# A change to a kernel

A Trainium2 kernel in raw Bass. Each change is traced through the code before it is run; then its result is given, and at the end why.

## The inputs

From the reference program:

~~~python
kernel_name = 'mk_prb_d2_jaxref_r8_631ba5'
~~~

The reference program's inputs, by name, type and shape:

~~~text
L0_attn_x: float32 [2, 1024, 128]
L0_attn_Wq: float32 [128, 128]
L0_attn_bq: float32 [128]
L0_attn_Wk: float32 [128, 128]
L0_attn_bk: float32 [128]
L0_attn_Wv: float32 [128, 128]
L0_attn_bv: float32 [128]
L0_attn_Wo: float32 [128, 128]
L0_attn_bo: float32 [128]
L0_ffn_Wr: float32 [8, 128]
L0_ffn_W1: float32 [8, 128, 512]
L0_ffn_b1: float32 [8, 512]
L0_ffn_W2: float32 [8, 512, 128]
L0_ffn_b2: float32 [8, 128]
L1_attn_Wq: float32 [1024, 128]
L1_attn_Wk: float32 [256, 128]
L1_attn_Wv: float32 [256, 128]
L1_attn_Wo: float32 [128, 1024]
L1_ffn_W_in: float32 [2040, 128]
L1_ffn_b_in: float32 [2040]
L1_ffn_W_out: float32 [128, 2040]
~~~

## The kernel

This version passes the check below. Parts that the changes do not touch are left out, as marked.

~~~python
import math
from contextlib import ExitStack
import numpy as np
import concourse.bass as bass
from concourse import mybir
ALU = mybir.AluOpType
ACT = mybir.ActivationFunctionType
AX = mybir.AxisListType
F32 = mybir.dt.float32
BF16 = mybir.dt.bfloat16
P = 128
B, S, D = 2, 1024, 128
NT = B * S // P
TB = S // P
CH = 512
# ... lines 16 to 19 left out
SHIFT0 = 64
NSH = 3
# ... lines 22 to 26 left out
VW1 = DH1 + 1
# ... lines 28 to 34 left out
class Chain:
    def __init__(self, eng, sem, start=0):
        self.eng, self.sem, self.start, self.n = eng, sem, start, 0
    def __call__(self, ins):
        ins.then_inc(self.sem, 1)
        self.n += 1
        self.eng.wait_ge(self.sem, self.start + self.n)
def is_at(n, value):
    return isinstance(n, int) and n == value
def wait(eng, sem, value):
    if not (isinstance(value, int) and value <= 0):
        eng.wait_ge(sem, value)
# ... lines 47 to 49 left out
    def sb(self, name, shape, dt=F32):
        return self.ctx.enter_context(self.nc.sbuf_tensor(f"{self.stage}_{name}", shape, dt))
    def ps(self, name, shape, dt=F32):
        return self.ctx.enter_context(self.nc.psum_tensor(f"{self.stage}_{name}", shape, dt))
    def sem(self, name):
        return self.ctx.enter_context(self.nc.semaphore(f"{self.stage}_{name}"))
def norm_rows(dve, chain, src, dst, stats, mv, rs, t1, var_ready, root_ready):
    for t in range(NT):
        last = dve.bn_stats(stats[:, t, :], src[:, t, :])
    chain(last)
    for t in range(NT):
        last = dve.bn_aggr(mv[:, t, :], stats[:, t, :])
# ... lines 62 to 73 left out
def project_layer0(nc, g):
    with ExitStack() as ctx:
# ... lines 76 to 91 left out
        ps_t = r.ps("ps_t", [P, 2, CH])
# ... lines 93 to 101 left out
        v_ready, v_kept, r_ready = r.sem("v_ready"), r.sem("v_kept"), r.sem("r_ready")
# ... lines 103 to 105 left out
        with nc.Block() as block:
            @block.sync
            def _(sp):
# ... lines 109 to 119 left out
                for w, order in enumerate(((0, 1, 0, 1, 2, 0), (0, 0, 1, 1, 0, 2))):
                    for b in range(B):
                        for s, part in enumerate(order):
                            sp.dma_start(g.d_stack0[w, b, :, s * DH0:(s + 1) * DH0, :],
                                         parts[:, w, part, b * S:(b + 1) * S]).then_inc(saved, 16)
                sp.wait_ge(saved, 16 * 2 * B * 6)
            @block.vector
            def _(dve):
                dve.memset(g.ones[:, :], 1.0).then_inc(ones_ready, 1)
# ... lines 129 to 145 left out
                for t in range(NT):
                    dve.wait_ge(v_ready, t + 1)
# ... lines 148 to 152 left out
            def _(act):
                act.wait_ge(var_ready, 1)
                act.activation(rs[:, 1, :], rs[:, 0, :], ACT.Sqrt).then_inc(root_ready, 1)
                for c in range(NCQ):
                    act.wait_ge(turned, c + 1)
                    act.activation(g.xnT[:, c * CH:(c + 1) * CH], ps_t[:, c % 2, :], ACT.Copy).then_inc(xnT_ready, 1)
# ... lines 159 to 173 left out
            def _(pe):
                pe.wait_ge(w_in, 16 * 12)
                for t in range(NT):
# ... lines 177 to 179 left out
                    last = pe.transpose(ps_t[:, (t // 4) % 2, (t % 4) * P:(t % 4 + 1) * P], xn[:, t, :], g.ident[:, :])
                    if t % 4 == 3:
                        last.then_inc(turned, 1)
# ... lines 183 to 190 left out
                for t in range(NT):
# ... lines 192 to 195 left out
                    pe.matmul(ps_v[:, t % 2, 0:P], g.ones[0:1, :], bv[0:1, :], start=False, stop=True).then_inc(v_ready, 1)
                for t in range(NT):
                    last = pe.matmul(ps_r[:, t, :], g.xnT[:, t * P:(t + 1) * P], wr[:, :], start=True, stop=True)
                last.then_inc(r_ready, 1)
def attend_layer0(nc, g):
    with ExitStack() as ctx:
        r = Room(nc, ctx, "a0")
        NQ = 4
        GR = 4
        GW = P // GR
        q = r.sb("q", [P, NQ, S], BF16)
# ... lines 207 to 212 stand in the diff
        shift = r.sb("shift", [P, 2, TB, NSH], BF16)
        PW = sum(S - j * P for j in range(TB))
        PO = [sum(S - a * P for a in range(j)) for j in range(TB)]
        prob = r.sb("prob", [P, 2, PW])
        oT = r.sb("oT", [P, S])
        osum = r.sb("osum", [P, TB, VW0])
        rec = r.sb("rec", [P, TB])
        ps_row = r.ps("ps_row", [P, 2, CH])
        ps_col = r.ps("ps_col", [P, 2, S])
        ps_out = r.ps("ps_out", [P, S])
        qk_in = [r.sem(f"qk_in{i}") for i in range(NQ)]
        blank, v_ready = r.sem("blank"), r.sem("v_ready")
        row_ready, row_read = r.sem("row_ready"), r.sem("row_read")
        shift_ready, step = r.sem("shift_ready"), r.sem("step")
# ... lines 227 to 232 stand in the diff
        NU = len(UNITS)
        CU = TB + 1
        STEPS = 4
        assert NU % 2 == 0 and CU % 2 == 1 and NH % NQ == 0
        def row_base(n):
            if is_at(n, 0):
                return NU
            if is_at(n, NH):
                return row_base(NH - 1) + 2
# ... lines 242 to 250 left out
        with nc.Block() as block:
            @block.sync
            def _(sp):
# ... lines 254 to 257 left out
                sp.wait_ge(blank, 2)
                for h in range(NQ):
                    load(h, h)
                with sp.Fori(1, NH // NQ) as i:
                    for h in range(NQ):
                        sp.wait_ge(col_ready, i * (NQ * CU) + (h - NQ + 1) * CU)
                        load(i * NQ + h, h)
            @block.gpsimd
            def _(pool):
                def values(n, p, first=False):
                    if not first:
# ... lines 269 to 280 stand in the diff
                    i, c = UNITS[u]
                    width = min(CH, (i + 1) * P - c * CH)
# ... lines 283 to 291 stand in the diff
                    last.then_inc(row_ready, 1)
                def pv(n, p, x):
                    bank = 0 if x == 1 else 1
                    if x == 0:
                        pe.wait_ge(v_ready, n + 1)
                        wait(pe, out_read, n)
                        pe.wait_ge(col_read, n * CU + (GR + 1))
                    if x == 2:
                        pe.wait_ge(col_read, n * CU + CU)
# ... lines 301 to 304 left out
                    for a in range(GR):
                        j = a if x < 2 else a + GR
                        lo, hi = max(j * P, bank * CH), (bank + 1) * CH
# ... lines 308 to 312 left out
                def section(n, i4, h):
                    p = h % 2
                    rows = not (is_at(n, NH - 1) or is_at(n, NH))
                    ahead = iter(range(NU if rows else 0))
                    def rows_ahead(count):
                        for u in [u for _, u in zip(range(count), ahead)]:
                            nh = (h + 1) % NQ
                            row_unit(n + 1, i4 + (h + 1) // NQ, nh, row_base(n) + u, u)
                    if not is_at(n, NH):
                        wait(pe, col_read, n * CU - 1)
# ... lines 323 to 326 left out
                        m.then_inc(col_ready, 1)
                    rows_ahead(2)
                    for j in range(TB):
                        if not is_at(n, NH):
                            wait(pe, col_read, n * CU + j)
                            if j == 0:
                                pe.wait_ge(col_read, n * CU + 1)
                            buf = (p + j + 1) % 2
                            n_q = S - j * P
                            for c in range(0, n_q, CH):
                                w = min(CH, n_q - c)
                                m = pe.matmul(ps_col[:, buf, c:c + w], k[:, h, j * P:(j + 1) * P],
                                              q[:, h, j * P + c:j * P + c + w], start=True, stop=True)
                                if c == 0:
# ... lines 341 to 347 stand in the diff
                    if not is_at(n, 0):
                        pe.wait_ge(out_read, n)
                        base = row_base(n) + (NU if rows else 0)
                        for x in range(2):
                            pe.wait_ge(row_read, base + (x - 1))
                            for i in range(4):
                                m = pe.transpose(ps_row[:, x, i * P:(i + 1) * P],
                                                 oT[:, (4 * x + i) * P:(4 * x + i + 1) * P], g.ident[:, :])
                            m.then_inc(row_ready, 1)
                pe.wait_ge(blank, 4)
# ... lines 358 to 361 left out
            def _(act):
                def section(n, i4, h):
                    p = h % 2
                    if not is_at(n, NH):
                        act.wait_ge(col_ready, n * CU + 1)
                        act.activation(q[SHIFT0:SHIFT0 + NSH, h, :], ps_col[0:NSH, p, :], ACT.Copy).then_inc(col_read, 1)
                    for j in range(TB):
                        if not is_at(n, NH):
                            act.wait_ge(col_ready, n * CU + (j + 2))
                            if j == 0:
                                wait(act, pv_done, n - 1)
                            act.activation(prob[:, p, PO[j]:PO[j] + S - j * P], ps_col[:, (p + j + 1) % 2, 0:S - j * P],
                                           ACT.Exp, scale=SCALE).then_inc(col_read, 1)
                        if j == 5 and not is_at(n, 0):
                            act.wait_ge(pv_done, n)
                            if not is_at(n, 1):
                                act.wait_ge(row_ready, row_base(n - 1) + (2 if is_at(n, NH) else NU + 2))
# ... lines 379 to 381 left out
            def _(dve):
                def peaks(n, p, base):
                    chain = Chain(dve, step, n * STEPS)
                    for u, (i, c) in enumerate(UNITS):
                        width = min(CH, (i + 1) * P - c * CH)
# ... lines 387 to 391 left out
                    wait(dve, col_ready, n * CU - (2 * CU - 1))
# ... lines 393 to 398 left out
                def keep(n, base):
                    wait(dve, kept, n)
                    for x in range(2):
                        dve.wait_ge(row_ready, base + (x + 1))
                        grouped = ps_row[:, x, :].rearrange("p (i a w) -> p i w a", a=GR, w=GW)[:, :, 0:VW0, :]
                        dve.tensor_reduce(osum[:, 4 * x:4 * x + 4, :], grouped, AX.X, ALU.add).then_inc(row_read, 1)
# ... lines 405 to 412 left out
                def section(n, i4, h):
                    rows = not (is_at(n, NH - 1) or is_at(n, NH))
# ... lines 415 to 418 left out
                set_up = Chain(dve, blank)
                dve.memset(q[:, :, :], 0.0)
                dve.memset(top[:, :, :], -3.0e38)
# ... lines 422 to 427 stand in the diff
def run_experts(nc, g):
    with ExitStack() as ctx:
        r = Room(nc, ctx, "ex")
# ... lines 431 to 444 left out
        with nc.Block() as block:
            @block.sync
            def _(sp):
# ... lines 448 to 453 left out
            def _(pe):
                pe.wait_ge(w_in, 48)
                def second(c, e, first):
# ... lines 457 to 479 left out
            def _(act):
                act.wait_ge(exp_in, 1)
                act.activation(pr[:, :, :], ta[:, :, :], ACT.Exp).then_inc(exp_out, 1)
# ... lines 483 to 496 left out
            def _(dve):
# ... lines 498 to 535 left out
def project_layer1(nc, g):
    with ExitStack() as ctx:
# ... lines 538 to 560 left out
        NQB = AHEAD + 2
        short = r.sb("short", [P, NQB, CH], BF16)
        keys = r.sb("keys", [P, B, KV1, TB, 2 * DH1 + 1], BF16)
        second = r.sb("second", [P, B, KV1, TB, P], BF16)
        kmean = r.sb("kmean", [P, B, KV1, TB], BF16)
        first = r.sb("first", [P, B, H1 // 2, TB, H1], BF16)
# ... lines 567 to 581 left out
        v_ready, v_kept = r.sem("v_ready"), r.sem("v_kept")
        q_ready, rot_a, rot_b, full_ready = r.sem("q_ready"), r.sem("rot_a"), r.sem("rot_b"), r.sem("full_ready")
        k_turned, k_kept, blank = r.sem("k_turned"), r.sem("k_kept"), r.sem("blank")
# ... lines 585 to 598 left out
        NU = len(UNITS)
# ... lines 600 to 602 left out
        with nc.Block() as block:
            @block.sync
            def _(sp):
# ... lines 606 to 624 left out
            def _(pe):
                pe.wait_ge(w_in, 16 * 10)
                def turn(t):
                    if t >= 2:
                        pe.wait_ge(oT_ready, 2 * (t - 1))
                    pe.transpose(ps_a[:, t % 2, 0:P], g.o0[:, t // TB, t % TB, :], g.ident[:, :])
                    pe.transpose(ps_a[0:NE, t % 2, P:2 * P], g.comb[:, t, :], g.ident[:, :]).then_inc(turned, 1)
# ... lines 632 to 688 left out
                def gather(u):
# ... lines 690 to 695 left out
                    for a in range(4):
                        last = pe.matmul(ps_b[0:H1, 1, a * P:(a + 1) * P], first[:, b, m, half * 4 + a, :],
# ... lines 698 to 735 left out
            def _(dve):
# ... lines 737 to 779 left out
                last = Chain(dve, done)
# ... lines 781 to 794 left out
            def _(pool):
                def add(v):
# ... lines 797 to 809 left out
                def place_means(b, n):
                    means = kmean[:, b, n, :].rearrange("p (m i h) -> p m i h", m=1, h=1).broadcast_to([P, 2, TB, H1])
                    mine = own[:, 2 * n:2 * n + 2, :].rearrange("p m (i h) -> p m i h", i=1).broadcast_to([P, 2, TB, H1])
                    pool.tensor_tensor(first[:, b, 2 * n:2 * n + 2, :, :], means, mine, ALU.mult).then_inc(first_ready, 1)
# ... lines 814 to 823 left out
            def _(act):
# ... lines 825 to 852 left out
                def shorten(u):
# ... lines 854 to 856 left out
                    act.activation(short[:, u % NQB, :], full[:, (NK + u) % NBUF, :], ACT.Copy).then_inc(short_ready, 1)
# ... lines 858 to 863 left out
                act.wait_ge(blank, 1)
# ... lines 865 to 878 left out
def attend_layer1(nc, g):
    with ExitStack() as ctx:
        r = Room(nc, ctx, "a1")
        NH = B * H1
# ... lines 883 to 886 left out
        NSC = 4
        AIM = AIM1
        STEADY = 16.0
# ... lines 890 to 906 stand in the diff
        below = r.sb("below", [P, PW])
        spare = r.sb("spare", [P, S])
        trash = r.sb("trash", [P, 2, S], BF16)
        kT = r.sb("kT", [P, 2, CH])
        v = r.sb("v", [P, 2, TB, VW1])
        oT = r.sb("oT", [P, S])
        wo = r.sb("wo", [VW1, H1, P + 1])
        short = r.sb("short", [P, PW], BF16)
        maskq = r.sb("maskq", [P, P], BF16)
        minus = r.sb("minus", [P, P], BF16)
# ... lines 917 to 942 left out
        verdict = r.sb("verdict", [P, TB + 1])
        flag = r.sb("flag", [1, TB + 1], mybir.dt.int32)
        again = r.sb("again", [P, ROUNDS, 8])
        thr = r.sb("thr", [P, TB])
        cutoff = r.sb("cutoff", [P, 2, TB])
        rec = r.sb("rec", [P, TB])
# ... lines 949 to 955 stand in the diff
        table_in, blank = r.sem("table_in"), r.sem("blank")
        s_ready, s_kept, step = r.sem("s_ready"), r.sem("s_kept"), r.sem("step")
        seeded, tallied, moved = r.sem("seeded"), r.sem("tallied"), r.sem("moved")
        found_ready, kinds, marked = r.sem("found_ready"), r.sem("kinds"), r.sem("marked")
        verdict_ready, flag_back, redo = r.sem("verdict_ready"), r.sem("flag_back"), r.sem("redo")
        cutoff_ready, gated = r.sem("cutoff_ready"), r.sem("gated")
        t_ready, t_read, pv_done = r.sem("t_ready"), r.sem("t_read"), r.sem("pv_done")
        oT_ready, proj_ready, x_kept, out_done = r.sem("oT_ready"), r.sem("proj_ready"), r.sem("x_kept"), r.sem("out_done")
        tick = r.sem("tick")
        def parts_of(n):
            if not isinstance(n, int):
                return True, True, True, True, True
            return n + 1 < NH, 0 <= n < NH, 1 <= n <= NH, 2 <= n <= NH + 1, 3 <= n <= NH + 2
# ... lines 969 to 976 left out
        def columns(h, i):
            return sc[:, h % NSC, OFF[i]:OFF[i] + (i + 1) * P]
# ... lines 979 to 981 left out
        with nc.Block() as block:
            @block.sync
            def _(sp):
# ... lines 985 to 1004 left out
                with sp.Fori(1, NH // 2 - 1) as i:
                    for p in range(2):
                        sp.wait_ge(s_ready, (i * 2 + p + 1) * TB)
                        load(i * 2 + 2 + p, p)
                        sp.wait_ge(pv_done, (i * 2 + p - 1) * TU)
                        load_v(i * 2 + p, p)
                for p in range(2):
                    sp.wait_ge(pv_done, (NH - 3 + p) * TU)
# ... lines 1013 to 1019 left out
            def _(pe):
                def scores(n, i2, p, j):
                    i = TILE[j]
                    if j == 0:
                        pe.wait_ge(qk_in[p], i2 * 32 + 32)
                    wait(pe, s_kept, n * TB + (j - 1))
                    width = (i + 1) * P
                    for c in range(0, width, CH):
                        w = min(CH, width - c)
                        pe.matmul(ps_s[:, j % 2, c:c + w], q[:, p, i * P:width], k[:, p, c:c + w],
                                  start=True, stop=True)
# ... lines 1031 to 1058 stand in the diff
                    if t == 0:
                        pe.wait_ge(oT_ready, n * 2 + 2)
                    if t == 6:
                        pe.wait_ge(x_kept, n * TB + 3)
                    weights = wo.rearrange("p h w -> p (h w)")[:, bass.ds((n % H1) * (P + 1), P + 1)]
# ... lines 1064 to 1077 stand in the diff
                    if ahead:
                        scores(n + 1, i2, p1, 2)
                    if leaving:
                        for t in range(6):
                            project(n - 3, t)
                    if ahead:
                        scores(n + 1, i2, p1, 3)
# ... lines 1085 to 1102 stand in the diff
            @block.gpsimd
            def _(pool):
                def seed(n, p):
                    pool.tensor_copy(search[:, p, 0:3, :], g.search.rearrange("p n k i -> p n (k i)")[
                        :, bass.ds(n, 1), 0:3 * TB].rearrange("p n (k i) -> p (n k) i", i=TB)).then_inc(seeded, 1)
                def section(n, i4, h):
                    ahead, _, sorting, _, _ = parts_of(n)
                    if sorting:
                        pool.sem_clear(tick)
                        wait(pool, marked, (n - 1) * EARLY)
# ... lines 1113 to 1115 left out
                        for j in range(EARLY):
# ... lines 1117 to 1121 left out
                            pool.wait_ge(kinds, (n - 1) * EARLY + (j + 1))
                            pool.tensor_tensor(lows(i), columns(h - 1, i), lows(i), ALU.mult).then_inc(marked, 1)
# ... lines 1124 to 1127 left out
            def _(act):
                def count(n, h, c, s):
# ... lines 1130 to 1137 left out
                    u = c * TB + s
                    wait(act, tallied, n * NTAL + (u - 1))
                    act.activation(trash[:, u % 2, 0:(i + 1) * P], columns(h, i), ACT.Sign,
# ... lines 1141 to 1158 stand in the diff
                    for x in range(2):
# ... lines 1160 to 1190 stand in the diff
            def _(dve):
                def section(n, i4, h):
                    ahead, counting, sorting, gating, leaving = parts_of(n)
                    p, p1 = h % 2, (h + 1) % 2
# ... lines 1195 to 1197 left out
                    def did(ins):
                        ins.then_inc(step, 1)
                        made[0] += 1
                        return made[0]
# ... lines 1202 to 1221 left out
                    def mark(i):
                        lane[i] = did(dve.scalar_tensor_tensor(lows(i), columns(hs, i), found[:, i:i + 1], columns(hs, i),
                                                               ALU.is_le, ALU.mult))
                    def sort(i, stage):
                        buf = lows(i)
                        if stage == 0 and i >= TB - EARLY:
                            dve.wait_ge(marked, (n - 1) * EARLY + (TB - i))
                            here()
                        else:
                            after(lane[i])
                        if stage == 0:
                            m = dve.max(sorted_[:, i, 0:8], buf)
                        elif stage == 1:
                            m = dve.match_replace(buf, sorted_[:, i, 0:8], buf, -3.0e38)
                        else:
                            m = dve.max(sorted_[:, i, 8:16], buf)
                        lane[i] = did(m)
                    def keep_scores(j):
                        i = TILE[j]
                        if j == 0:
                            wait(dve, t_ready, (n - 2) * TU)
                        wait(dve, s_kept, (n + 1) * TB + j)
                        dve.wait_ge(s_ready, (n + 1) * TB + (j + 1))
                        shift = g.search.rearrange("p n k i -> p n (k i)")[:, bass.ds(n + 1, 1), 3 * TB + i:3 * TB + i + 1]
                        dve.tensor_scalar(columns(h + 1, i), ps_s[:, j % 2, 0:(i + 1) * P],
                                          shift.rearrange("p n i -> p (n i)"), None, ALU.subtract, ALU.max,
                                          accum_out=peak[:, (h + 1) % NSC, i:i + 1]).then_inc(s_kept, 1)
                    def flags():
                        dve.wait_ge(flag_back, n - 1)
                        return did(dve.tensor_scalar(flag[:, TB:TB + 1], ps_flag[:, TB:TB + 1], float(TB * P), None, ALU.add))
                    def do_again(i):
                        w = (i + 1) * P
                        dve.sem_clear(redo)
                        chain = Chain(dve, redo)
                        src = columns(hg, i)
                        chain(dve.max(again[:, 0, :], src))
# ... lines 1258 to 1263 left out
                        chain(dve.tensor_scalar(columns(hg, i), columns(hg, i), top, None, ALU.subtract))
                    def judge(number):
                        after(number)
                        any_bad = dve.value_load(flag[0:1, TB:TB + 1], min_val=0, max_val=8 * TB * P)
                        with dve.If(any_bad > 0):
                            dve.sem_clear(redo)
                            Chain(dve, redo)(dve.tensor_scalar(flag[:, 0:TB], ps_flag[:, 0:TB], float(P), None, ALU.add))
                            do_again(0)
                            for i in range(1, TB):
                                is_bad = dve.value_load(flag[0:1, i:i + 1], min_val=0, max_val=8 * P)
                                with dve.If(is_bad > 0):
                                    do_again(i)
                    def cut_off():
                        dve.scalar_tensor_tensor(cutoff[:, p, :], thr[:, :], STEEP, ceiling[:, :],
                                                 ALU.mult, ALU.min).then_inc(cutoff_ready, 1)
                    def shares(x):
                        lo, hi = ((0, 3), (3, 6), (6, 8))[x]
                        dve.wait_ge(proj_ready, (n - 3) * TB + hi)
                        here()
                        after(did(dve.reciprocal(rec[:, lo:hi], projected[PROJ[lo][0]][:, 0:hi - lo, P])))
                    def leave(x):
                        lo, hi = ((0, 3), (3, 6), (6, 8))[x]
                        out = g.x.rearrange("p (b t) d -> p b (t d)", b=B)
                        for t in range(lo, hi):
                            bank, a = PROJ[t]
                            xs = out[:, bass.ds((n - 3) // H1, 1), t * P:(t + 1) * P].rearrange("p b d -> p (b d)")
                            dve.scalar_tensor_tensor(xs, projected[bank][:, a, 0:P], rec[:, t:t + 1], xs, ALU.mult,
                                                     ALU.add).then_inc(x_kept, 1)
# ... lines 1292 to 1295 left out
                    if is_at(n, -1):
# ... lines 1297 to 1299 left out
                        dve.sem_inc(blank, 3)
                        dve.wait_ge(table_in, 16 * 7)
                        after(did(dve.tensor_scalar(wide_aim[:, :], wide[:, :], AIM, None, ALU.add)))
                    def first_move():
# ... lines 1304 to 1313 left out
                        dve.scalar_tensor_tensor(trials[:, p, 1, :], fac[:, :], -4.0 * AIM, base[:, p, :],
                                                 ALU.mult, ALU.add).then_inc(moved, 1)
# ... lines 1316 to 1319 left out
                    def second_move():
# ... lines 1321 to 1341 left out
                        number = did(dve.tensor_tensor(fac[:, :], fac[:, :], num[:, :], ALU.mult))
                        yield
                        after(number)
                        dve.scalar_tensor_tensor(trials[:, p, 2, :], fac[:, :], 8.0 * STEADY, trials[:, p, 1, :],
                                                 ALU.mult, ALU.add).then_inc(moved, 1)
                    first = first_move() if counting else iter(())
                    second = second_move() if counting else iter(())
# ... lines 1349 to 1444 stand in the diff
                        did(dve.tensor_scalar(bad[:, 0, :], peak[:, hs % NSC, :], FAR, None, ALU.is_ge))
                        after(made[0])
                        number = did(dve.tensor_reduce(thr[:, :], picked[:, :, :], AX.X, ALU.add))
                        did(dve.scalar_tensor_tensor(bad[:, 1, :], peak[:, hs % NSC, :], -FAR, bad[:, 0, :],
                                                     ALU.is_le, ALU.add))
                        after(made[0])
                        after(did(dve.scalar_tensor_tensor(bad[:, 2, :], thr[:, :], 0.0, hits[:, :],
                                                           ALU.is_le, ALU.subtract)))
                        after(did(dve.tensor_tensor(bad[:, 3, :], bad[:, 2, :], limit[:, :], ALU.min)))
                        after(did(dve.tensor_tensor(verdict[:, 0:TB], bad[:, 3, :], bad[:, 1, :], ALU.add)))
                        dve.tensor_reduce(verdict[:, TB:TB + 1], verdict[:, 0:TB], AX.X, ALU.add).then_inc(verdict_ready, 1)
# ... lines 1456 to 1458 left out
                dve.wait_ge(x_kept, NH * TB)
def walk_trees(nc, g):
    with ExitStack() as ctx:
# ... lines 1462 to 1472 left out
        ps_t = r.ps("ps_t", [P, 2, CH])
# ... lines 1474 to 1476 left out
        masked, t_ready, t_read, f_ready, f_read = (r.sem("masked"), r.sem("t_ready"), r.sem("t_read"), r.sem("f_ready"),
# ... lines 1478 to 1482 left out
        with nc.Block() as block:
            @block.sync
            def _(sp):
# ... lines 1486 to 1490 left out
            def _(pool):
# ... lines 1492 to 1501 left out
            def _(pe):
# ... lines 1503 to 1513 left out
                def outputs(t, p, first):
# ... lines 1515 to 1517 left out
                    def turn(x):
                        if not (first and p == 0 and x < 2):
                            pe.wait_ge(t_read, t * NCK + (x - 1))
                        for c in range(4 * x, min(4 * x + 4, NCH)):
                            w = P if c < NCH - 1 else LASTW
                            m = pe.transpose(ps_t[0:w, x % 2, (c % 4) * P:(c % 4 + 1) * P],
                                             act_v[:, p, c * P:c * P + w], g.ident[:, :])
                        m.then_inc(t_ready, 1)
# ... lines 1526 to 1546 left out
            def _(act):
# ... lines 1548 to 1573 left out
            def _(dve):
# ... lines 1575 to 1581 left out
                def walk(t, p):
# ... lines 1583 to 1588 left out
                    for d in range(DEPTH):
                        lo, nx = 2 ** d - 1, 2 ** (d + 1) - 1
# ... lines 1591 to 1601 left out
                def add(t):
# ... lines 1603 to 1623 left out
        g.ident = r.sb("ident", [P, P])
# ... lines 1625 to 1627 left out
        g.ones = r.sb("ones", [P, P])
# ... lines 1629 to 1684 left out
    for _ in range(60):
# ... lines 1686 to 1726 left out
~~~

## The check

Each version is built for the chip and then run in the instruction-level simulator with its race detector on. The run must end, and the outputs must be finite and agree with the reference within bounds. A version can fail by a data race, a semaphore race, a deadlock, NaN or inf, wrong values, a read of memory that it has not written, or a refusal by the build. The simulator fills memory that was never written with NaN and refuses most reads of bytes that still belong to an earlier tile.

## Change 1, to the kernel above

~~~diff
--- before.py
+++ after.py
@@ -207,6 +207,7 @@
         k = r.sb("k", [P, NQ, S], BF16)
         v = r.sb("v", [P, 2, TB, GW])
         nil = r.sb("nil", [P, CH], BF16)
+        none = r.sb("none", [P, S], BF16)
         top = r.sb("top", [P, TB, 2])
         peak = r.sb("peak", [P, TB])
         left = r.sb("left", [P, TB])
@@ -227,6 +228,7 @@
         col_ready, col_read = r.sem("col_ready"), r.sem("col_read")
         pv_done, out_read = r.sem("pv_done"), r.sem("out_read")
         rec_ready, kept = r.sem("rec_ready"), r.sem("kept")
+        cleared = r.sem("cleared")
         NH = B * H0
         SCALE = float(1.0 / (8.0 ** 0.5))
         UNITS = [(i, c) for i in range(TB) for c in range((i * P) // CH + 1)]
@@ -269,12 +271,23 @@
                         pool.wait_ge(pv_done, n - 1)
                     src = g.v0.rearrange("p n j w -> p n (j w)")[:, bass.ds(n, 1), :]
                     pool.tensor_copy(v[:, p, :, 0:VW0], src.rearrange("p o (j w) -> p (o j) w", w=VW0)).then_inc(v_ready, 1)
-                pool.wait_ge(blank, 3)
+                def clear(n, h):
+                    pool.wait_ge(v_ready, n + 2)
+                    pool.wait_ge(col_ready, n * CU + CU)
+                    pool.tensor_tensor(q[SHIFT0:SHIFT0 + NSH, h, :], none[SHIFT0:SHIFT0 + NSH, :],
+                                       none[SHIFT0:SHIFT0 + NSH, :], ALU.add).then_inc(cleared, 1)
+                    pool.wait_ge(cleared, n + 1)
+                pool.wait_ge(blank, 4)
                 values(0, 0, True)
                 values(1, 1, True)
-                with pool.Fori(1, NH // 2) as i:
-                    values(i * 2, 0)
-                    values(i * 2 + 1, 1)
+                clear(0, 0)
+                values(2, 0)
+                clear(1, 1)
+                values(3, 1)
+                with pool.Fori(1, NH // NQ) as i:
+                    for h in range(NQ):
+                        clear(i * NQ + (h - 2), (h + 2) % NQ)
+                        values(i * NQ + h, h % 2)
             @block.tensor
             def _(pe):
                 def row_unit(n, i4, h, unit, u):
@@ -283,9 +296,10 @@
                     diag = (i + 1) * P <= (c + 1) * CH
                     if u == 0:
                         pe.wait_ge(qk_in[h], i4 * 32 + 32)
+                        wait(pe, cleared, i4 * NQ + (h - NQ + 1))
                     wait(pe, row_read, unit - 1)
-                    last = pe.matmul(ps_row[:, u % 2, 0:width], q[0:SHIFT0, h, i * P:(i + 1) * P],
-                                     k[0:SHIFT0, h, c * CH:c * CH + width], start=True, stop=True)
+                    last = pe.matmul(ps_row[:, u % 2, 0:width], q[:, h, i * P:(i + 1) * P],
+                                     k[:, h, c * CH:c * CH + width], start=True, stop=True)
                     if diag:
                         last = pe.matmul(ps_row[:, u % 2, width - P:width], g.identb[:, :], g.maskq[:, :],
                                          start=False, stop=True, skip_group_check=True)
@@ -341,7 +355,7 @@
                                     m = pe.matmul(ps_col[:, buf, 0:P], g.identb[:, :], g.maskk[:, :],
                                                   start=False, stop=True, skip_group_check=True)
                             m.then_inc(col_ready, 1)
-                        rows_ahead(2 if j in (0, 2) else 1)
+                        rows_ahead(2)
                         if j in (0, 2, 4) and not is_at(n, 0):
                             pv(n - 1, 1 - p, j // 2)
                     rows_ahead(NU)
@@ -422,6 +436,7 @@
                 set_up(dve.memset(k[:, :, :], 0.0))
                 set_up(dve.memset(k[SHIFT0:SHIFT0 + NSH, :, :], 1.0))
                 set_up(dve.memset(v[:, :, :, :], 0.0))
+                dve.memset(none[:, :], 0.0)
                 set_up(dve.memset(nil[:, :], 0.0))
                 peaks(0, 0, 0)
                 heads(dve, section)
@@ -890,17 +905,19 @@
         LESS = 2 * TOPK - 0.25
         STEEP = 2.0 ** 60
         FAR = 80.0
-        EARLY = 2
+        EARLY = 3
         PW = sum((i + 1) * P for i in range(TB))
         OFF = [sum((a + 1) * P for a in range(i)) for i in range(TB)]
         TILE = [TB - 1 - j for j in range(TB)]
         HALF = TB // 2
-        CHUNKS = [(c, max(c, lo), lo + HALF) for lo in (HALF, 0) for c in range(lo + HALF)]
+        CHUNKS = ([((0, 0, 4),), ((1, 1, 4), (3, 3, 4))] + [((c, HALF, TB),) for c in range(5)]
+                  + [((5, 5, 8), (7, 7, 8)), ((6, 6, 8), (2, 2, 4))])
+        NARROW = 2
+        LAST = (2, 6)
+        GATES = [0, 1, 2, 3, 7, 6, 5, 4]
         TU = len(CHUNKS)
-        EARLY_CHUNKS = 2 * HALF
         NTAL = COUNTS * TB
         PROJ = [(t // 3, t % 3) for t in range(6)] + [(0, 0), (0, 1)]
-        assert TU % 2 == 0
         q = r.sb("q", [P, 2, S])
         k = r.sb("k", [P, 2, S])
         sc = r.sb("sc", [P, NSC, PW])
@@ -949,7 +966,7 @@
         ps_s = r.ps("ps_s", [P, 2, S])
         ps_t = r.ps("ps_t", [P, 2, CH])
         ps_o = r.ps("ps_o", [P, 2, CH])
-        ps_flag = ps_t[0:1, 0, 0:TB + 1]
+        ps_flag = ps_s[0:1, 1, S - 16:S - 16 + TB + 1]
         projected = [ps_o[:, x, 0:3 * (P + 1)].rearrange("p (t w) -> p t w", w=P + 1) for x in range(2)]
         qk_in = [r.sem(f"qk_in{i}") for i in range(2)]
         v_in = [r.sem(f"v_in{i}") for i in range(2)]
@@ -1031,28 +1048,33 @@
                     m = pe.matmul(ps_s[:, j % 2, width - P:width], g.identb[:, :], maskq[:, :],
                                   start=False, stop=True, skip_group_check=True)
                     m.then_inc(s_ready, 1)
-                def turn(n, h, x):
-                    c, lo, hi = CHUNKS[x]
+                def turn(n, h, u, x):
                     if x == 0:
                         pe.wait_ge(gated, n * TB + HALF)
-                    if x == EARLY_CHUNKS:
+                    if x == NARROW:
                         pe.wait_ge(gated, n * TB + TB)
                     wait(pe, t_read, n * TU + (x - 1))
-                    for a in range(hi - lo):
-                        i, out = lo + a, ps_t[:, x % 2, a * P:(a + 1) * P]
-                        pe.matmul(out, columns(h, i)[:, c * P:(c + 1) * P], g.ident[:, :], is_transpose=True,
-                                  start=True, stop=False)
-                        m = pe.matmul(out, short[:, OFF[i] + c * P:OFF[i] + (c + 1) * P], minus[:, :],
-                                      start=False, stop=True)
+                    a = 0
+                    for c, lo, hi in CHUNKS[x]:
+                        for i in range(lo, hi):
+                            out = ps_t[:, u % 2, a * P:(a + 1) * P]
+                            pe.matmul(out, columns(h, i)[:, c * P:(c + 1) * P], g.ident[:, :], is_transpose=True,
+                                      start=True, stop=False)
+                            m = pe.matmul(out, short[:, OFF[i] + c * P:OFF[i] + (c + 1) * P], minus[:, :],
+                                          start=False, stop=True)
+                            a += 1
                     m.then_inc(t_ready, 1)
-                def weigh(n, n2, p, x):
-                    c, lo, hi = CHUNKS[x]
+                def weigh(n, n2, p, u, x):
                     if x == 0:
                         wait(pe, x_kept, n * TB)
                         pe.wait_ge(v_in[p], n2 * 16 + 16)
                     pe.wait_ge(t_read, n * TU + (x + 1))
-                    m = pe.matmul(ps_o[0:VW1, lo // HALF, (lo % HALF) * P:CH],
-                                  v[:, p, c, :], kT[:, x % 2, 0:(hi - lo) * P], start=(c == 0), stop=(c == hi - 1))
+                    a = 0
+                    for c, lo, hi in CHUNKS[x]:
+                        b = a + hi - lo
+                        m = pe.matmul(ps_o[0:VW1, lo // HALF, (lo % HALF) * P:CH], v[:, p, c, :],
+                                      kT[:, u % 2, a * P:b * P], start=(c == 0), stop=(c in LAST))
+                        a = b
                     m.then_inc(pv_done, 1)
                 def project(n, t):
                     x, a = PROJ[t]
@@ -1064,14 +1086,10 @@
                     m = pe.matmul(projected[x][:, a, :], oT[0:VW1, t * P:(t + 1) * P], weights, start=True, stop=True)
                     m.then_inc(proj_ready, 1)
                 def section(n, i4, h):
-                    ahead, _, _, gating, leaving = parts_of(n)
+                    ahead, _, sorting, gating, leaving = parts_of(n)
                     late = not isinstance(n, int) or n + 2 < NH
                     p1 = (h + 1) % 2
                     i2 = i4 * 2 + (h + 1) // 2
-                    if gating:
-                        pe.wait_ge(verdict_ready, n - 1)
-                        wait(pe, t_read, (n - 2) * TU)
-                        pe.matmul(ps_flag, g.ones[:, 0:1], verdict[:, :], start=True, stop=True).then_inc(flag_back, 1)
                     if is_at(n, -1):
                         scores(0, 0, 0, 0)
                         scores(0, 0, 0, 1)
@@ -1085,18 +1103,22 @@
                     if leaving:
                         project(n - 3, 6)
                         project(n - 3, 7)
+                    odd = h % 2
                     if gating:
-                        turn(n - 2, h + 2, 0)
-                        turn(n - 2, h + 2, 1)
+                        turn(n - 2, h + 2, odd, 0)
+                        turn(n - 2, h + 2, odd + 1, 1)
                     for x in range(TU):
+                        if sorting and x == TU - 1:
+                            pe.wait_ge(verdict_ready, n)
+                            pe.matmul(ps_flag, g.ones[:, 0:1], verdict[:, :], start=True, stop=True).then_inc(flag_back, 1)
                         if gating:
-                            weigh(n - 2, i4 * 2 + h // 2 - 1, h % 2, x)
+                            weigh(n - 2, i4 * 2 + h // 2 - 1, h % 2, odd + x, x)
                             if x + 2 < TU:
-                                turn(n - 2, h + 2, x + 2)
-                        if ahead and x < HALF:
-                            scores(n + 1, i2, p1, HALF + x)
-                        if late and x in (9, 11):
-                            scores(n + 2, i4 * 2 + (h + 2) // 2, 1 - p1, x // 2 - 4)
+                                turn(n - 2, h + 2, odd + x, x + 2)
+                        if ahead and x in (0, 1, 3, 5):
+                            scores(n + 1, i2, p1, HALF + (x + 1) // 2)
+                        if late and x in (6, 7):
+                            scores(n + 2, i4 * 2 + (h + 2) // 2, 1 - p1, x - 6)
                 pe.wait_ge(blank, 3)
                 pe.wait_ge(table_in, 16 * 7)
                 sections(pe, section)
@@ -1141,18 +1163,16 @@
                                    scale=-1.0, bias=trials[:, p, c, i:i + 1],
                                    accum_out=balance[:, p, c, i:i + 1]).then_inc(tallied, 1)
                 def gate(n, h, j):
-                    i = TILE[j]
+                    i = GATES[j]
                     if j == 0:
                         act.wait_ge(cutoff_ready, n + 1)
                         wait(act, t_ready, n * TU)
                     act.activation(short[:, OFF[i]:OFF[i] + (i + 1) * P], columns(h, i), ACT.Relu, scale=-STEEP,
                                    bias=cutoff[:, h % 2, i:i + 1]).then_inc(gated, 1)
-                def weights(n, x):
-                    _, lo, hi = CHUNKS[x]
+                def weights(n, u, x):
                     act.wait_ge(t_ready, n * TU + (x + 1))
                     wait(act, pv_done, n * TU + (x - 1))
-                    w = (hi - lo) * P
-                    act.activation(kT[:, x % 2, 0:w], ps_t[:, x % 2, 0:w], ACT.Exp).then_inc(t_read, 1)
+                    act.activation(kT[:, u % 2, :], ps_t[:, u % 2, :], ACT.Exp).then_inc(t_read, 1)
                 def copy_out(n):
                     act.wait_ge(pv_done, n * TU + TU)
                     wait(act, proj_ready, n * TB)
@@ -1160,31 +1180,27 @@
                         act.activation(oT[0:VW1, x * CH:(x + 1) * CH], ps_o[0:VW1, x, :], ACT.Copy).then_inc(oT_ready, 1)
                 def section(n, i4, h):
                     _, counting, _, gating, leaving = parts_of(n)
+                    odd = h % 2
                     for s in range(TB):
                         if counting:
                             count(n, h, 0, s)
-                        if leaving and s == 1:
+                        if leaving and s == 2:
                             copy_out(n - 3)
                     if gating:
-                        for j in range(HALF):
+                        for j in range(TB):
                             gate(n - 2, h + 2, j)
                     for s in range(TB):
                         if counting:
                             count(n, h, 1, s)
                         if gating and s % 2:
-                            weights(n - 2, s // 2)
+                            weights(n - 2, odd + s // 2, s // 2)
                     if gating:
-                        for j in range(HALF, TB):
-                            gate(n - 2, h + 2, j)
-                        weights(n - 2, HALF)
+                        weights(n - 2, odd + HALF, HALF)
                     for s in range(TB):
                         if counting:
                             count(n, h, 2, s)
                         if gating and s % 2:
-                            weights(n - 2, HALF + 1 + s // 2)
-                    if gating:
-                        for x in range(2 * HALF + 1, TU):
-                            weights(n - 2, x)
+                            weights(n - 2, odd + HALF + 1 + s // 2, HALF + 1 + s // 2)
                 act.wait_ge(blank, 3)
                 sections(act, section)
             @block.vector
@@ -1349,96 +1365,94 @@
                     if sorting:
                         tally()
                         split_tally()
-                    if gating:
-                        flagged = flags()
                     if ahead:
                         keep_scores(0)
                         keep_scores(1)
+                    if sorting:
+                        mark(4)
+                    if gating:
+                        flagged = flags()
+                    if sorting:
+                        mark(3)
                     if gating:
                         judge(flagged)
                         after(made[0])
                         cut_off()
+                    next(first, None)
+                    if sorting:
+                        mark(2)
+                    next(first, None)
                     if leaving:
                         shares(0)
+                    next(first, None)
+                    if leaving:
                         shares(1)
                         leave(0)
+                    for _ in first:
+                        pass
+                    if leaving:
                         leave(1)
-                    if sorting:
-                        mark(5)
-                    next(first, None)
                     if ahead:
                         keep_scores(2)
-                    next(first, None)
                     if sorting:
-                        mark(4)
-                    next(first, None)
-                    if sorting:
-                        mark(3)
-                    next(first, None)
+                        mark(1)
+                        sort(4, 0)
+                        mark(0)
+                        sort(3, 0)
+                        sort(4, 1)
+                        sort(3, 1)
                     if leaving:
                         shares(2)
                         leave(2)
-                    if sorting:
-                        mark(2)
-                        sort(5, 0)
-                        mark(1)
-                        sort(4, 0)
-                        mark(0)
-                    for _ in first:
-                        pass
-                    if sorting:
-                        sort(5, 1)
-                        sort(4, 1)
                     if ahead:
                         keep_scores(3)
                     if sorting:
-                        sort(5, 2)
-                        sort(3, 0)
                         sort(4, 2)
-                        sort(3, 1)
                         sort(2, 0)
+                        sort(3, 2)
+                        sort(2, 1)
+                        sort(7, 0)
+                        sort(2, 2)
                     if ahead:
                         keep_scores(4)
                     if sorting:
-                        sort(3, 2)
-                        sort(7, 0)
-                        sort(2, 1)
+                        sort(7, 1)
+                        sort(1, 0)
+                        sort(7, 2)
+                        sort(1, 1)
+                        sort(6, 0)
                     next(second, None)
                     if sorting:
-                        sort(7, 1)
+                        sort(6, 1)
                     next(second, None)
                     if ahead:
                         keep_scores(5)
                     next(second, None)
                     if sorting:
-                        sort(2, 2)
-                    next(second, None)
-                    if sorting:
-                        sort(1, 0)
+                        sort(1, 2)
                     next(second, None)
                     if sorting:
                         sort(0, 0)
                     next(second, None)
                     if sorting:
-                        sort(1, 1)
+                        sort(0, 1)
+                    next(second, None)
+                    if sorting:
+                        sort(0, 2)
                     for _ in second:
                         pass
-                    if sorting:
-                        sort(7, 2)
                     if ahead:
                         keep_scores(6)
                     if sorting:
-                        sort(6, 0)
-                        sort(0, 1)
-                        sort(1, 2)
+                        sort(6, 2)
+                        sort(5, 0)
                     if ahead:
                         keep_scores(7)
                     if sorting:
-                        sort(6, 1)
-                        sort(0, 2)
+                        sort(5, 1)
                         rank = found2[:, :].rearrange("p (s o) -> p s o", o=1).broadcast_to([P, TB, NB])
                         number = did(dve.tensor_tensor(hit[:, :, :], iota[:, :, :], rank, ALU.is_equal))
-                        sort(6, 2)
+                        sort(5, 2)
                         after(made[0])
                         did(dve.tensor_reduce(hits[:, :], hit[:, :, :], AX.X, ALU.add))
                         number = did(dve.tensor_tensor(picked[:, :, :], hit[:, :, :], sorted_[:, :, :], ALU.mult))
~~~

### Trace

1. Hunks in order.
- a0: new SBUF `none` [P, S] bf16, semaphore `cleared`.
- a0 Pool: `clear` zeroes `q[64:67, h]`; `blank` wait 3 to 4; loop regrouped by NQ.
- a0 PE `row_unit`: waits `cleared`, contracts over 128 partitions; `rows_ahead(2)` at every j.
- a0 DVE: `memset(none)`.
- a1: EARLY 3, CHUNKS regrouped, NARROW, LAST, GATES; `ps_flag` moves to `ps_s[0:1, 1, 1008:1017]`.
- a1 PE: `turn`/`weigh` take parity u; flag matmul moves to x == TU-1; `scores` slots move.
- a1 ACT: `gate` by GATES, all eight together; `weights` full width.
- a1 DVE: reordered.

2. `none`. `blank` counts: k zero 1, k ones 2, v 3, `nil` 4. `memset(none)` precedes the `nil` memset on the in-order DVE queue, and Pool now waits `blank` 4. The three `clear` operands are SBUF, bf16, and start at partition 64: legal on Pool.

3. `clear` against q slot h. Loop trip i=1, h=0 gives `clear(2, 2)`; the last is `clear(NH-3, 1)`. Heads NH-2 and NH-1 need no clear, since no later head reuses their slots. `col_ready >= n*CU+CU` means all column matmuls of head n are complete. The last of them waited `col_read >= n*CU+7`, so ACT's write of `q[64:67]` is also behind it. `row_unit` for head m waits `cleared >= m-3`, that is clear(m-4), the same slot; the highest needed is NH-4, and NH-2 are issued. ACT's next write into the slot follows PE's row units, so follows the clear. `load` runs under the same `col_ready` value as `clear`; its rows are left out (lines 254 to 257). Heads 0 to 3 read zeros from `memset(q)`.

4. a0 deadlock? `clear(n)` needs section n's columns; `values(n+2)` then needs `pv_done >= n+1`, made in section n+1, which needs `v_ready >= n+1` and cleared(n-2), both earlier on Pool. UNITS has 12 entries; `rows_ahead(2)` exhausts them at j=4 in unchanged order. Units 0 and 1 still precede the j loop, and of the column semaphores `peaks` waits only on `col_ready` of head n-2. No cycle.

5. CHUNKS. TU = 2+5+2 = 9. Blocks per chunk: 4, 3+1, 4 five times, 3+1, 2+2; each fills 512 columns, so the full-width `Exp` reads written PSUM. Bank 0 gets c=0,1,3,2 over tiles c..3; bank 1 gets c=0..4, 5, 7, 6. All 36 pairs appear. `start=(c == 0)` opens each bank, and the last writers are c=2 and c=6, matching LAST. Groups sit in separate banks.

6. Parity. Head m=n-2 chunk x uses buffer (h+x)%2; TU is odd, so the global index m*9+x has the same parity. `turn(..., odd + x, x + 2)` agrees. `t_read >= m*TU+x-1` covers the read two chunks back; ACT calls `weights` for x=0..3, 4, 5..8, nine in all.

7. `gated`. GATES[0:4] are tiles 0..3, what chunks 0 and 1 need at HALF; chunk NARROW=2 waits for all TB. `gate` j=0 waits `t_ready >= m*TU`, all earlier turns done.

8. Flag counts. The matmul now runs when `sorting` (1..NH), waiting `verdict_ready >= n`; `flags()` in section n+1 waits `flag_back >= n`. The counts agree. `verdict` is rewritten at the end of section n+1, after `flags()`.

9. Flag write against `ps_s` buffer 1. Each buffer is 4 KiB, so columns 512..1023 of buffer 1 are bank 3, holding the flag. TILE[j] = 7-j. Widths on buffer 1: j=1 896, j=3 640, j=5 384, j=7 128. Columns 1008..1016 are never written by scores, so no data overlap. Bank overlap remains: j=1 and j=3 reach bank 3.

10. PE in section n: x=7 issues `scores(n+2, j=1)` into banks 2 and 3; x=8 writes the flag into bank 3. Is DVE reading bank 3 then? `keep_scores(1)` of that score sits in DVE section n+1 and waits only `s_kept` and `s_ready`. DVE enters section n+1 straight after incrementing `verdict_ready` to n. PE's flag matmul waits on exactly that increment. After it, both engines are free: PE writes `ps_s[0:1, 1, 1008:1017]`, and DVE runs `tally`, `split_tally`, `keep_scores(0)`, then `keep_scores(1)` reading `ps_s[:, 1, 0:896]` on all partitions. The `flag_back` wait is in `flags()`, and the diff places it after: `keep_scores(0)`, `keep_scores(1)`, `mark(4)`, `flagged = flags()`. In the passing code `flags()` came first and the flag lay in `ps_t`. `s_ready` for that score was raised at x=7, before the flag matmul, so it orders nothing here. The bodies of `tally` and `split_tally` are left out; `flag_back` is waited on only in the printed `flags()`. For n=1: PE waits `verdict_ready >= 1` and writes; DVE section 2 `keep_scores(1)` waits `s_ready >= 3*8+2`, met already. No semaphore joins the write and the read. They share bank 3 and quadrant 0. The Trainium skill, "PSUM — Partial Sum Buffer", states that two engines on one bank and quadrant collide even at disjoint columns, and that guards go by bank and quadrant, not address. This is an unordered pair.

11. Flag read against PE. `flags()` reads bank 3 before `keep_scores(2)` in DVE order. PE `scores(n+1, j=2)` writes buffer 0; j=3 on buffer 1 waits `s_kept >= (n+1)*TB+2`, which is `keep_scores(1)` only. `flags()` now comes after `keep_scores(1)`. Between j=2 and j=3, PE runs `project(n-3, 0..5)`, which waits `oT_ready` from ACT, not on DVE's `flags()`; `x_kept` is awaited only at t == 6. So j=3, width 640, writes columns 512..639 of bank 3 with nothing ordering it after `flags()` or the second `ps_flag` read in `judge`. A second unordered pair on bank 3, first in section 2, where `leaving` is false and j=3 follows j=2 directly.

12. Accumulation bits. The flag's `start=True` clears bits in bank 3, but the mask matmul of j=1 (columns 768..895) was issued at x=7, and matmuls complete in program order. Closed.

13. DVE marks and sorts. Marks cover 4,3,2,1,0; tiles 7,6,5 come from Pool, with waits `TB-i` of 1,2,3 under EARLY 3. Every tile has stages 0,1,2 in order after its mark. `mark(4)` now precedes `judge`; it touches `columns(hs)`, and `do_again` `columns(hg)`, a different head. The order after `found` rests on left-out lines 1202 to 1221.

14. a1 deadlock? PE x=8 waits the verdict, which needs `keep_scores(7)`, issued by PE at x=5. `scores(n+2, j=1)` waits `s_kept >= (n+2)*TB`, the same point. `copy_out` at s=2 waits `pv_done` of the previous section's x=8, which needs only the previous verdict. `cut_off` precedes `next(first)`, so gates and counts do not wait in a circle.

15. Weighing. Layer 0 counts close, with `load`'s rows unseen. Chunks, parity and flag counts close, and no cycle appears. The faults are steps 10 and 11: TensorE writes and DVE reads on bank 3, quadrant 0, with no semaphore path between them, on every head from section 2. The bytes are disjoint, so a detector working by address alone would stay quiet. The forecast is a PSUM bank conflict, reported as a data race.

Verdict before the run: it fails with a data race (chance of passing: 38 in 100).

### Result

The version failed with a data race.

~~~text
PsumBankConflict: PSUM bank conflict (core 0): DVE READ(a1_ps_s) and the earlier PE WRITE(a1_ps_s) both use PSUM bank 3, partitions 0-31, and nothing orders them: the earlier instruction is PE instruction #4299 and engine DVE is only synchronized with PE instructions through #4298.
Prior Instruction I-7331 :  PE Matmult wait:S[a1_verdict_ready]>=1 out=[dt.float32@a1_ps_s_set+2032:[[2048, 1], [1, 9]]] in=[dt.float32@a1_verdict_set:[[9, 128], [1, 9]], dt.float32@g_ones_set:[[128, 128], [1, 1]]] start_tensor_calc=True stop_tensor_calc=True tile_size=(128, 32) tile_position=(0, 0)  update:S[a1_flag_back]++1
Current Instruction I-11395 : DVE TensorScalarPtr wait:S[a1_s_ready]>=26 out=[dt.float32@a1_sc_set+16512:[[18432, 128], [1, 896]], dt.float32@a1_peak_set+30:[[32, 128], [1, 1]]] in=[dt.float32@a1_ps_s_set+1024:[[2048, 128], [1, 896]], dt.float32@g_search_set+126:[[1024, 128], [1, 1]]] op0=AluOpType.subtract reverse0=False op1=AluOpType.max reverse1=False apply_transpose=False is_tensor_scalar_addr=False is_scalar_tensor_tensor=False is_tensor_tensor_scan=False negate_second_output=False  update:S[a1_s_kept]++1
~~~

## Why change 1 failed

Another version passed the same check. Against the failing version:

~~~diff
--- before.py
+++ after.py
@@ -966,7 +966,6 @@
         ps_s = r.ps("ps_s", [P, 2, S])
         ps_t = r.ps("ps_t", [P, 2, CH])
         ps_o = r.ps("ps_o", [P, 2, CH])
-        ps_flag = ps_s[0:1, 1, S - 16:S - 16 + TB + 1]
         projected = [ps_o[:, x, 0:3 * (P + 1)].rearrange("p (t w) -> p t w", w=P + 1) for x in range(2)]
         qk_in = [r.sem(f"qk_in{i}") for i in range(2)]
         v_in = [r.sem(f"v_in{i}") for i in range(2)]
@@ -1073,7 +1072,7 @@
                     for c, lo, hi in CHUNKS[x]:
                         b = a + hi - lo
                         m = pe.matmul(ps_o[0:VW1, lo // HALF, (lo % HALF) * P:CH], v[:, p, c, :],
-                                      kT[:, u % 2, a * P:b * P], start=(c == 0), stop=(c in LAST))
+                                      kT[:, u % 2, a * P:b * P], start=(c == 0), stop=(c == LAST[lo // HALF]))
                         a = b
                     m.then_inc(pv_done, 1)
                 def project(n, t):
@@ -1110,7 +1109,8 @@
                     for x in range(TU):
                         if sorting and x == TU - 1:
                             pe.wait_ge(verdict_ready, n)
-                            pe.matmul(ps_flag, g.ones[:, 0:1], verdict[:, :], start=True, stop=True).then_inc(flag_back, 1)
+                            pe.matmul(ps_t[0:1, 1 - odd, 0:TB + 1], g.ones[:, 0:1], verdict[:, :], start=True,
+                                      stop=True).then_inc(flag_back, 1)
                         if gating:
                             weigh(n - 2, i4 * 2 + h // 2 - 1, h % 2, odd + x, x)
                             if x + 2 < TU:
@@ -1264,7 +1264,7 @@
                                           accum_out=peak[:, (h + 1) % NSC, i:i + 1]).then_inc(s_kept, 1)
                     def flags():
                         dve.wait_ge(flag_back, n - 1)
-                        return did(dve.tensor_scalar(flag[:, TB:TB + 1], ps_flag[:, TB:TB + 1], float(TB * P), None, ALU.add))
+                        return did(dve.tensor_scalar(flag[:, TB:TB + 1], ps_t[0:1, p, TB:TB + 1], float(TB * P), None, ALU.add))
                     def do_again(i):
                         w = (i + 1) * P
                         dve.sem_clear(redo)
@@ -1283,7 +1283,7 @@
                         any_bad = dve.value_load(flag[0:1, TB:TB + 1], min_val=0, max_val=8 * TB * P)
                         with dve.If(any_bad > 0):
                             dve.sem_clear(redo)
-                            Chain(dve, redo)(dve.tensor_scalar(flag[:, 0:TB], ps_flag[:, 0:TB], float(P), None, ALU.add))
+                            Chain(dve, redo)(dve.tensor_scalar(flag[:, 0:TB], ps_t[0:1, p, 0:TB], float(P), None, ALU.add))
                             do_again(0)
                             for i in range(1, TB):
                                 is_bad = dve.value_load(flag[0:1, i:i + 1], min_val=0, max_val=8 * P)
~~~

The change puts `ps_flag` at `ps_s[0:1, 1, S - 16:S - 16 + TB + 1]`. I-7331 writes it at offset 2032 = 1024 + 1008, in bank 3, after only `verdict_ready >= 1`. I-11395 is `keep_scores(1)` of section 2 (`s_ready >= 3*8 + 2 = 26`). It reads 896 columns of buffer 1, and columns 512..895 lie in bank 3. That count came from the mask matmul of `scores(3, ..., 1)`, issued just before the flag matmul, and the `flag_back` wait in `flags()` now follows `keep_scores(1)`.

The rule comes from the message and the Trainium skill, "PSUM — Partial Sum Buffer": two engines on one bank and quadrant collide even at disjoint columns. Where they overlap, a chip reports status 1004 and can read wrong data (not run). In the original kernel the flag lay in `ps_t` and `flags()` preceded `keep_scores`.

The repair cures it. The flag goes to `ps_t[0:1, 1 - odd, 0:TB + 1]`, chunk 7's bank, whose ACT read `weigh` awaited at x=7 (`t_read >= n * TU + (x + 1)`). DVE reads `ps_t[0:1, p, ...]` after `flag_back`. The next `turn` there waits on `gated`, behind `cutoff_ready`, raised after `judge`. The second pair, `scores` j=3 against `flags()`, is gone too. The repair also changes `stop=(c in LAST)` to `stop=(c == LAST[lo // HALF])` in `weigh`. That flag belongs to matmuls into `ps_o` and has no part in the reported pair on `ps_s`; it was not run on its own.

The trace in hindsight. Step 10 decided it: it named the flag matmul, `keep_scores(1)` of section 2, `s_ready >= 26`, bank 3 and quadrant 0, as the message does. Step 5 is incomplete: the last writers do match LAST, yet `stop=(c in LAST)` also sets `stop` on c=2 of bank 1, in the middle of that group, and the message does not show whether that matters. The result settles the doubt of step 15: the detector goes by bank and partitions 0-31, not by address. It also shows that the unprinted `tally` and `split_tally` do not order the pair. The second pair, in step 11, follows from the code but is not reported (not run). The rows of `load` in step 3, "`peaks` waits only on `col_ready`" in step 4, and the order after `found` in step 13 rested on left-out lines.

To carry over. When a small PSUM output is moved into spare columns of another buffer, work out its bank and quadrant, and find a semaphore path between its accesses and every other engine's access to that bank, on both the write side and the read side. Disjoint columns do not separate them.
